# A change to a kernel

A Trainium2 kernel in raw Bass. Each change is traced through the code before it is run; then its result is given, and at the end why.

## The inputs

The reference program's inputs, by name, type and shape:

~~~text
x: float32 [4, 256, 256]
fside_BxSxS_0: float32 [4, 256, 256]
cond_512: float32 [4, 64]
L0_cond_w: float32 [256]
L0_cond_u: float32 [256]
L0_ffn_w_router: float32 [256]
L0_ffn_wq: float32 [256, 2048]
L0_ffn_bq: float32 [2048]
L0_ffn_wk: float32 [256, 1024]
L0_ffn_bk: float32 [1024]
L0_ffn_wv: float32 [256, 1024]
L0_ffn_bv: float32 [1024]
L0_ffn_wo: float32 [2048, 256]
L0_ffn_w_gate: float32 [256, 1024]
L0_ffn_w_up: float32 [256, 1024]
L0_ffn_w_down: float32 [1024, 256]
L0_ffn_ln1_w: float32 [256]
L0_ffn_ln2_w: float32 [256]
L1_cond_w: float32 [256]
L1_cond_u: float32 [256]
L1_ffn_gate_w: float32 [256, 64]
L1_ffn_bias: float32 [64]
L1_ffn_w_gate: float32 [64, 256, 96]
L1_ffn_w_up: float32 [64, 256, 96]
L1_ffn_w_down: float32 [64, 96, 256]
L1_ffn_ws_gate: float32 [256, 96]
L1_ffn_ws_up: float32 [256, 96]
L1_ffn_ws_down: float32 [96, 256]
L2_cond_w: float32 [256]
L2_cond_u: float32 [256]
L2_ffn_gate_w: float32 [8, 256]
L2_ffn_w_up: float32 [704, 256]
L2_ffn_w_gate: float32 [704, 256]
L2_ffn_w_down: float32 [256, 704]
L2_ffn_up_A: float32 [8, 16, 256]
L2_ffn_up_B: float32 [8, 704, 16]
L2_ffn_gate_A: float32 [8, 16, 256]
L2_ffn_gate_B: float32 [8, 704, 16]
L2_ffn_down_A: float32 [8, 16, 704]
L2_ffn_down_B: float32 [8, 256, 16]
L3_cond_w: float32 [256]
L3_cond_u: float32 [256]
L3_ffn_w_gating: float32 [2, 256, 1024]
L3_ffn_w_linear: float32 [1024, 256]
~~~

## The kernel

This version passes the check below. Parts that the changes do not touch are left out, as marked.

~~~python
from contextlib import ExitStack
import numpy as np
import concourse.bass as bass
import concourse.mybir as mybir
F32, BF16, U32, I32, I16 = (mybir.dt.float32, mybir.dt.bfloat16, mybir.dt.uint32, mybir.dt.int32, mybir.dt.int16)
ALU = mybir.AluOpType
ACT = mybir.ActivationFunctionType
AX = mybir.AxisListType
P = 128
B, T, C = 4, 256, 256
N = B * T
CT = C // P
NT = N // P
TD = 64
LAYERS = 4
CHUNK = 512
NCH = N // CHUNK
TOP = T // 8
HD, NH, NKV = 128, 16, 8
QK = NH + NKV
F0 = 1024
F0T = F0 // P
PICKED = -3e38
NOWHERE = 3e38
E1, K1, F1, G1, KG1 = 64, 6, 96, 8, 4
CAP = 2 * (2 * 128 * K1 // E1)
SLOTS = E1 * CAP
ST = SLOTS // P
GE = 8
NG = E1 // GE
GS = GE * CAP
GT = GS // P
ROW = C + E1
XRING = 12
LOW = -1e30
E2, R2, H2 = 8, 16, 704
H2T = (H2 + P - 1) // P
H2W = [min(P, H2 - i * P) for i in range(H2T)]
F3 = 1024
F3T = F3 // P
# ... lines 41 to 43 left out
K_ID, K_IOTA, K_DESC = 0, P, P + N
K_CAUS = K_DESC + N
K_TAB = K_CAUS + P
TABW = 192
K_JM = K_TAB + 2 * TABW
K_BB = K_JM + TOP
K_EM = K_BB + 1
K_W = K_EM + ST * E1
V_W, V_U, V_WR, V_LN1, V_LN2 = 0, 8, 16, 18, 20
V_TINY, V_CAP = 22, 23
V_N = 24
EUK_MAX = float(np.exp(np.float32(30.0)))
DEN_MIN = 1e-8
def build(nc, I, out):
    ctx = ExitStack()
    with ctx:
        def sb(name, shape, dt=F32):
            return ctx.enter_context(nc.sbuf_tensor(name, shape, dt))
        sems = {}
        def S(name):
            if name not in sems:
                sems[name] = ctx.enter_context(nc.semaphore(name))
            return sems[name]
        xT, kT, ekT, ekvT, cT = (sb(n, [P, CT, N]) for n in ("xT", "kT", "ekT", "ekvT", "cT"))
        ratio = [sb(f"ratio{i}", [P, CT, N]) for i in range(2)]
# ... lines 69 to 72 left out
        vecs = sb("vecs", [P, V_N])
        tsum, tf, dsc, nosc = (sb(n, [P, B]) for n in ("tsum", "tf", "dsc", "nosc"))
        dw = sb("dw", [P, 2 * LAYERS])
        dec = sb("dec", [P, 2 * LAYERS, B])
        AC = 25780
        arena = sb("arena", [P, AC])
        bank = [ctx.enter_context(nc.psum_tensor(f"bank{i}", [P, CHUNK], F32)) for i in range(8)]
        scratch = nc.dram_tensor("token_rows", [N + 1, ROW], F32, kind="Internal").ap()
        slotd = nc.dram_tensor("slot_tokens", [E1, CAP], F32, kind="Internal").ap()
        ident = const[:, K_ID:K_ID + P]
        iota = const[:, K_IOTA:K_IOTA + N]
# ... lines 84 to 86 left out
        jmask = const[:, K_JM:K_JM + TOP]
        bbase = const[:, K_BB:K_BB + 1]
        emask = const[:, K_EM:K_EM + ST * E1].rearrange("p (t e) -> p t e", e=E1)
        def at(off, *dims, rows=P):
            n = int(np.prod(dims))
            assert off + n <= AC, (off, dims)
            v = arena[0:rows, off:off + n]
            if len(dims) == 2:
                v = v.rearrange("p (a b) -> p a b", b=dims[1])
            if len(dims) == 3:
                v = v.rearrange("p (a b c) -> p a b c", b=dims[1], c=dims[2])
            return v
# ... lines 99 to 106 left out
        su0 = at(o, F0T, P); hm0 = at(o + 1024, F0T, P); o += 3072
        rot_a, rot_b = at(o, CHUNK), at(o + 512, CHUNK); o += 1024
        spread4 = at(o - 1024, P, rows=B)
        vtok = at(o, NKV, HD); o += 1024
        qkT = at(o, QK, P); oT0 = at(o, NH, P); o += 3072
        bias8 = at(o, 512, rows=8); o += 512
        xs, xn, ao, x1, dl, sq = (at(o + i * C, C) for i in range(6)); o += 6 * C
        hT0 = h2T0 = at(o, CT, P); o += CT * P
        cs = at(o, TABW); o += TABW
        wbat = at(o, CT, B * B); o += CT * B * B
        scr = at(o, T, rows=B); top4 = at(o + 256, TOP, rows=B); m8a = at(o + 288, 8, rows=B)
        vsel = at(o + 296, TOP); o += 352
# ... lines 119 to 121 left out
        GW = GE * (2 * CT * F1 + C)
# ... lines 123 to 125 left out
        xg = at(o, XRING, ROW)
        sc1, sb1, tm1, mk1, w1 = (at(o + i * 512, NT, E1) for i in range(5))
        hi4, lo4 = at(o + 2560, 64, 4), at(o + 2816, 64, 4)
        hi2, mi2, lo2 = (at(o + 3072 + 128 * i, 64, 2) for i in range(3)); o += XRING * ROW
        xgT = [at(o + 768 * i, CT, GS) for i in range(2)]; ctok1 = at(o, NT, C); o += 1536
        outT1 = at(o, CT, GS); o += 768
        st1 = [at(o + GT * N // 2 * i, GT * N // 2).bitcast(BF16).rearrange("p (t n) -> p t n", n=N) for i in range(2)]
        o += GT * N
        PW = 3 * GT * C // 2
        part1 = [at(o, PW).bitcast(BF16).rearrange("p (s t c) -> p s t c", s=3, t=GT)]; val1 = at(o, N, rows=E1); o += 1536
        sg1, h1 = at(o, GS, rows=F1), at(o + GS, GS, rows=F1); zrow = at(o, ROW, rows=1); o += 2 * GS
        shg, shh = at(o, N, rows=F1), at(o + N, N, rows=F1); wsel = at(o, ST // 2, E1)
        part1.append(at(o + ST // 2 * E1, PW).bitcast(BF16).rearrange("p (s t c) -> p s t c", s=3, t=GT)); o += 2 * N
        gw1 = at(o, CT, E1); o += CT * E1
        wsg, wsu = at(o, CT, F1), at(o + CT * F1, CT, F1); o += 2 * CT * F1
        wsd = at(o, C, rows=F1); o += C
        bias1 = at(o, E1); o += E1
        outw = at(o, GT, C)
        gs1, m8b = at(o, NT, G1), at(o + 64, NT, 8); o += 256
        gmk, gpn = at(o + 256, 64), at(o + 320, 64); o += 384
        m8c = at(o, NT, 8); o += 192
# ... lines 147 to 149 left out
        tokf, toki, wslot = at(o, ST), at(o + ST, ST), at(o + 2 * ST, ST); o += 3 * ST
# ... lines 151 to 155 left out
        wdn2, adn, bdn = at(5120, H2T, C), at(6656, H2T, P), at(7424, C)
        wg3 = at(7680, CT * F3).bitcast(BF16).rearrange("p (a b) -> p a b", a=CT)
        o = 10240
        zu, zg = at(o, N), at(o + N, N); lbuf = [at(o + 512 * i, 512) for i in range(8)]; o += 4096
        mt2, cw2 = at(o - 2048, N, rows=2 + 2 * E2), at(o - 1024, N, rows=2)
        spread2 = at(o + 2 * N, 2, P, rows=2 + 2 * E2)
        m1b, m2b, c1b, c2b = (at(o + N * i, N) for i in range(4)); o += 4 * N
        zu1, zud, zg1, zgd = (at(o + N * i, N) for i in range(4)); o += 4 * N
        lg2, v82, i82, i82f = (at(o + 64 * i, NT, E2) for i in range(4)); o += 256
        oh2 = at(o, NT, 2 + 2 * E2); o += NT * (2 + 2 * E2)
        s2 = at(o, 16, rows=2); gw2 = at(o + 16, CT, E2); o += 32
        wl3 = at(o, F3T * C // 2).bitcast(BF16).rearrange("p (a b) -> p a b", b=C); o += F3T * C // 2
        assert o <= AC, o
        c8 = wA[:, 0, :].bitcast(BF16).rearrange("p (a b) -> p a b", a=CT)
        mg3, tmp3 = wB, wD
        low3 = wA[:, 1, :].bitcast(BF16).rearrange("p (a b) -> p a b", a=CT)
        nan3 = ekvT[:, 1, 0:CHUNK].bitcast(BF16).rearrange("p (a b) -> p a b", a=CT)
        def pair3(t, ct, off):
            return t[:, ct, off:off + CHUNK].bitcast(BF16).rearrange("p (a b) -> p a b", a=2)
# ... lines 175 to 182 left out
        def l2bufs(it):
            return lbuf[0], lbuf[1], lbuf[3 + (it % 2)], lbuf[2], lbuf[5 + (it % 2)], lbuf[7]
# ... lines 185 to 207 left out
            def experts(g):
                if g >= 2:
                    sp.wait_ge(S("ffn1_done"), g - 1)
                r = ring[g % 2]
                e = slice(g * GE, (g + 1) * GE)
                sp.dma_start(r["g"], I["w_gate1"][:, e, :]).then_inc(S(f"ring{g % 2}_in"), 16)
                sp.dma_start(r["u"], I["w_up1"][:, e, :]).then_inc(S(f"ring{g % 2}_in"), 16)
                sp.dma_start(r["d"], I["w_down1"][:, e, :]).then_inc(S(f"ring{g % 2}_in"), 16)
# ... lines 216 to 251 left out
        def _(pool):
            steps = [0]
            def step(ins):
                steps[0] += 1
                ins.then_inc(S("pool_step"), 1)
                pool.wait_ge(S("pool_step"), steps[0])
# ... lines 258 to 268 left out
            for t in range(ST):
                if t >= XRING:
                    pool.wait_ge(S("xgT_done"), (t - XRING) // GT + 1)
                    pool.wait_ge(S("wslot_ready"), 1)
                g.indirect_dma_start(xg[:, t % XRING, :], None, scratch[:, :],
                                     bass.IndirectOffsetOnAxis(ap=toki[:, t:t + 1].bitcast(U32), axis=0)
                                     ).then_inc(S(f"gather{t // GT % 4}"), 16)
# ... lines 276 to 292 left out
        def _(act):
            steps = [0]
            def step(ins):
                steps[0] += 1
                ins.then_inc(S("act_step"), 1)
                act.wait_ge(S("act_step"), steps[0])
            s = nc.scalar
            def euk(l):
                for ct in range(CT):
                    u = vecs[:, V_U + 2 * l + ct:V_U + 2 * l + ct + 1]
                    if l == 0:
                        s.activation(ratio[1][:, ct, :], kT[:, ct, :], ACT.Exp, bias=u).then_inc(S("euk_ready"), 1)
                    else:
                        act.wait_ge(S("den_summed"), CT * (l - 1) + ct + 1)
                        s.activation(wD[:, ct, :], kT[:, ct, :], ACT.Exp, bias=u).then_inc(S("euk_ready"), 1)
            def guess_log(l):
                act.wait_ge(S("den_ready"), l)
                s.activation(ratio[l % 2][:], wC[:], ACT.Ln, bias=vecs[:, V_TINY:V_TINY + 1]).then_inc(S("guess_step"), 1)
            def guess_cut(l):
                act.wait_ge(S("guess_step"), 2 * l + 1)
                s.activation(ratio[l % 2][:], ratio[l % 2][:], ACT.Relu, bias=vecs[:, V_CAP:V_CAP + 1]).then_inc(S("guess_step"), 1)
            def guess_exp(l):
                act.wait_ge(S("guess_step"), 2 * l + 2)
                s.activation(ratio[l % 2][:], ratio[l % 2][:], ACT.Exp, bias=vecs[:, V_CAP:V_CAP + 1],
                             scale=-1.0).then_inc(S("guess_ready"), 1)
            def gate(l):
                for ct in range(CT):
                    if l == 0:
                        act.wait_ge(S("x_in"), 16)
                    else:
                        act.wait_ge(S(f"x{l}_ready"), 2 * ct + 2)
                    s.activation(cT[:, ct, :], xT[:, ct, :], ACT.Sigmoid).then_inc(S("sig_ready"), 1)
            def gate3(ch):
                cc = slice(ch * CHUNK, (ch + 1) * CHUNK)
                act.wait_ge(S("x3_ready"), 2 * ch + 2)
                s.activation(cT[:, :, cc], xT[:, :, cc], ACT.Sigmoid).then_inc(S("sig3_ready"), 1)
# ... lines 329 to 338 left out
            for j in range(4):
                ct, ch = divmod(j, NCH)
                act.wait_ge(S("den0_done"), j + 1)
                last = s.activation(ratio[0][:, ct, ch * CHUNK:(ch + 1) * CHUNK], bank[j][:], ACT.Ln, bias=vecs[:, V_TINY:V_TINY + 1])
            last.then_inc(S("guess_step"), 1)
            guess_cut(0)
            guess_exp(0)
            for j in range(4):
                act.wait_ge(S("ctr0_done"), j + 1)
# ... lines 348 to 354 left out
            act.wait_ge(S("score0_ready"), 1)
            s.activation(col0[:, 8:9], col0[:, 2:3], ACT.Sigmoid).then_inc(S("gate0_ready"), 1)
            guess_log(1)
            guess_cut(1)
            guess_exp(1)
            for j in range(2):
                act.wait_ge(S("qkv_done"), 7 + j)
# ... lines 362 to 390 left out
                s.copy(shh[:, j * CHUNK:(j + 1) * CHUNK], bank[j][0:F1, :]).then_inc(S("shu_read"), 1)
            euk(2)
            guess_log(2)
            guess_cut(2)
            guess_exp(2)
            for g in range(NG):
                for ct in range(CT):
                    act.wait_ge(S("xgT_done"), g + 1)
                    if g >= 2:
                        act.wait_ge(S("gu1_done"), g - 1)
                    s.copy(xgT[g % 2][:, ct, :], bank[6 + ct][:, 0:GS]).then_inc(S("xgT_ready"), 1)
                if g == 4:
                    euk(3)
                if g == 6:
                    guess_log(3)
                if g == 7:
                    guess_cut(3)
                    guess_exp(3)
                act.wait_ge(S("gu1_done"), g + 1)
                if g >= 1:
                    act.wait_ge(S("h1_ready"), g)
                s.activation(sg1, bank[4][0:F1, 0:GS], ACT.Silu).then_inc(S("sg1_ready"), 1)
                for ct in range(CT):
                    act.wait_ge(S("ffn1_done"), g + 1)
                    if g >= 1:
                        act.wait_ge(S("outtr_done"), g)
                    s.copy(outT1[:, ct, :], bank[6 + ct][:, 0:GS]).then_inc(S("outT_ready"), 1)
            gate(2)
            for i in range(4):
                z, j = divmod(i, 2)
                act.wait_ge(S("z2_done"), i + 1)
# ... lines 422 to 460 left out
        def _(dve):
            steps = [0]
            def step(ins):
                steps[0] += 1
                ins.then_inc(S("dve_step"), 1)
                dve.wait_ge(S("dve_step"), steps[0])
            v = nc.vector
            def back(buf, ct, b, lo, hi):
                return buf[:, ct, b * T + lo:b * T + hi][:, ::-1]
            def both_ways(l, ct, b, fwd, bwd, x):
                d = dec[:, 2 * l + ct, b:b + 1].to_broadcast([P, T])
                v.tensor_tensor_scan(fwd[:, ct, b * T:(b + 1) * T], d, x[:, ct, b * T:(b + 1) * T], 0.0, ALU.mult, ALU.add)
                return v.tensor_tensor_scan(back(bwd, ct, b, 0, T - 1), back(x, ct, b, 1, T), d[:, 0:T - 1], 0.0, ALU.add, ALU.mult)
            def last_tokens(bwd):
                v.memset(bwd[:].rearrange("p c (b t) -> p c b t", b=B)[:, :, :, T - 1], 0.0)
            def den_scans(l, ct, b):
                both_ways(l, ct, b, wC, wD, ekT).then_inc(S("den_scans"), 1)
            def num_scans(l, ct, b):
                both_ways(l, ct, b, wA, wB, ekvT).then_inc(S("num_scans"), 1)
            def den_sum(l, ct):
                dve.wait_ge(S("den_scans"), 8 * l + 4 * ct + 4)
                v.tensor_tensor(wC[:, ct, :], wC[:, ct, :], wD[:, ct, :], ALU.add).then_inc(S("den_summed"), 1)
            def den(l, ct):
                dve.wait_ge(S("euk_ready"), CT * l + ct + 1)
                dve.wait_ge(S("den_summed"), CT * (l - 1) + ct + 1)
                last = v.scalar_tensor_tensor(wC[:, ct, :], wD[:, ct, :], EUK_MAX, wC[:, ct, :], ALU.min, ALU.add)
                if ct == CT - 1:
                    last.then_inc(S("den_ready"), 1)
            def num_sum(l, ct):
                dve.wait_ge(S("num_scans"), 8 * l + 4 * ct + 4)
                v.tensor_tensor(wA[:, ct, :], wA[:, ct, :], wB[:, ct, :], ALU.add).then_inc(S("quot_terms"), 1)
            def num_own(l, ct):
                v.scalar_tensor_tensor(wD[:, ct, :], wD[:, ct, :], EUK_MAX, kT[:, ct, :], ALU.min, ALU.mult).then_inc(S("num_own"), 1)
            def num(l, ct):
                dve.wait_ge(S("num_own"), CT * l + ct + 1)
                dve.wait_ge(S("quot_terms"), 3 * CT * (l - 1) + ct + 1)
                v.tensor_tensor(wA[:, ct, :], wA[:, ct, :], wD[:, ct, :], ALU.add).then_inc(S("quot_terms"), 1)
            def newton(l, ct):
                y, t = ratio[l % 2][:, ct, :], wC[:, ct, :]
                dve.wait_ge(S("guess_ready"), l + 1)
                step(v.scalar_tensor_tensor(t, t, DEN_MIN, y, ALU.max, ALU.mult))
                v.scalar_tensor_tensor(t, t, -2.0, y, ALU.add, ALU.mult).then_inc(S("quot_terms"), 1)
            def quotient(l):
                dve.wait_ge(S("quot_terms"), 3 * CT * l)
                for b in range(B):
                    last = v.scalar_tensor_tensor(ratio[l % 2][:, :, b * T:(b + 1) * T], wA[:, :, b * T:(b + 1) * T],
                                                  nosc[:, b:b + 1], wC[:, :, b * T:(b + 1) * T], ALU.mult, ALU.mult)
                last.then_inc(S("ratio_ready"), 1)
            def cond(l):
                dve.wait_ge(S("ratio_ready"), l)
                for ct in range(CT):
                    dve.wait_ge(S("sig_ready"), 2 * l + ct + 1)
                    v.tensor_tensor(cT[:, ct, :], cT[:, ct, :], ratio[l % 2][:, ct, :], ALU.mult).then_inc(S("c_ready"), 1)
# ... lines 514 to 589 left out
            def sumsq(x, c):
                step(v.tensor_tensor(sq, x, x, ALU.mult))
                step(v.reduce_sum(col0[:, c:c + 1], sq, AX.X))
                v.tensor_scalar(col0[:, c:c + 1], col0[:, c:c + 1], 1.0 / C, 1e-6, ALU.mult, ALU.add).then_inc(S("ssq0"), 1)
# ... lines 594 to 737 left out
            dve.wait_ge(S("slotT_done"), 1)
            step(v.tensor_scalar(tokf, bank[4][:, 0:ST], -1.0, float(N), ALU.mult, ALU.add))
            v.tensor_copy(toki.bitcast(U32), tokf).then_inc(S("toki_ready"), 1)
            def slot_weights(h):
                for t in range(4):
                    dve.wait_ge(S(f"gather{t}"), 16 * GT * (h + 1))
                if h == 0:
                    dve.wait_ge(S("shdown_done"), 1)
                step(v.tensor_tensor(wsel, xg[:, :, C:ROW], emask[:, h * XRING:(h + 1) * XRING, :], ALU.mult))
                v.reduce_sum(wslot[:, h * XRING:(h + 1) * XRING], wsel, AX.X).then_inc(S("wslot_ready"), 1)
                dve.wait_ge(S("wslot_ready"), h + 1)
            dve.wait_ge(S("gather0"), 16 * GT)
            for ct in range(CT):
                for b in range(B):
                    num_scans(2, ct, b)
            slot_weights(0)
            for g in range(NG):
                if g == 4:
                    slot_weights(1)
                dve.wait_ge(S("sg1_ready"), g + 1)
                if g >= 1:
                    dve.wait_ge(S("ffn1_done"), g)
                v.tensor_tensor(h1, sg1, bank[5][0:F1, 0:GS], ALU.mult).then_inc(S("h1_ready"), 1)
                if g >= 2:
                    dve.wait_ge(S("scat1_done"), (g - 1) * GT)
                for t in range(GT):
                    i = g * GT + t
                    v.tensor_scalar(st1[g % 2][:, t, :], iota, tokf[:, i:i + 1], None, ALU.is_equal).then_inc(S("st1_ready"), 1)
                if g == 0:
                    num_sum(2, 0)
                    num_sum(2, 1)
                    num_own(2, 0)
                if g == 1:
                    newton(2, 0)
                    newton(2, 1)
                if g == 2:
                    dve.wait_ge(S("ratio_ready"), 2)
                    last_tokens(wD)
                    den_scans(3, 0, 0)
                    den_scans(3, 0, 1)
                    den_scans(3, 0, 2)
                if g == 3:
                    den_scans(3, 1, 2)
                    den_scans(3, 1, 3)
                    den_sum(3, 0)
                if g == 4:
                    num_scans(3, 0, 2)
                    num_scans(3, 0, 3)
                    num_scans(3, 1, 0)
                if g == 5:
                    den(3, 0)
                    den(3, 1)
                if g == 6:
                    num_own(3, 0)
                    num_own(3, 1)
                dve.wait_ge(S("outtr_done"), g + 1)
                for t0, t1_, bk in ((0, 2, 4), (2, 3, 5)):
                    n = t1_ - t0
                    i = g * GT + t0
                    v.tensor_tensor(outw[:, t0:t1_, :], bank[bk][:, 0:n * C].rearrange("p (a c) -> p a c", a=n),
                                    wslot[:, i:i + n].unsqueeze(2).to_broadcast([P, n, C]), ALU.mult).then_inc(S("out1_ready"), 1)
                dve.wait_ge(S("out1_ready"), 2 * g + 2)
                for s_ in range(2):
                    step(v.tensor_copy(part1[g % 2][:, s_, :, :], outw))
                    step(v.tensor_tensor(outw, outw, part1[g % 2][:, s_, :, :], ALU.subtract))
                v.tensor_copy(part1[g % 2][:, 2, :, :], outw).then_inc(S("part1_ready"), 1)
                dve.wait_ge(S("part1_ready"), g + 1)
                if g == 0:
                    num_own(2, 1)
                    num(2, 0)
                    num(2, 1)
                if g == 1:
                    quotient(2)
                if g == 2:
                    den_scans(3, 0, 3)
                    den_scans(3, 1, 0)
                    den_scans(3, 1, 1)
                if g == 3:
                    den_sum(3, 1)
                    num_scans(3, 0, 0)
                    num_scans(3, 0, 1)
                if g == 4:
                    num_scans(3, 1, 1)
                    num_scans(3, 1, 2)
                    num_scans(3, 1, 3)
                if g == 5:
                    num_sum(3, 0)
                    num_sum(3, 1)
                if g == 6:
                    num(3, 0)
                    num(3, 1)
            newton(3, 0)
            newton(3, 1)
            quotient(3)
            for i in range(4):
                ct, ch = divmod(i, 2)
                if i == 0:
                    dve.wait_ge(S("scat1_done"), ST)
                xx = xT[:, ct, ch * CHUNK:(ch + 1) * CHUNK]
                v.tensor_tensor(xx, xx, bank[i][:], ALU.add).then_inc(S("x2_ready"), 1)
            cond(2)
            dve.wait_ge(S("logit2_done"), 1)
            step(v.tensor_copy(lg2, bank[4][:, 0:NT * E2].rearrange("p (t e) -> p t e", e=E2)))
            for t in range(NT):
# ... lines 842 to 860 left out
            def masks(k):
                for j in range(2):
                    dve.wait_ge(S("mb2_done"), 2 * k + j + 1)
                    v.tensor_scalar((m1b, m2b)[k][:, j * CHUNK:(j + 1) * CHUNK], bank[4 + 2 * k + j][:], 2.0, None,
                                    ALU.mult).then_inc(S("mb2_ready"), 1)
                dve.wait_ge(S("mb2_ready"), 2 * k + 2)
# ... lines 867 to 938 left out
            def out3(ch):
                for ct in range(CT):
                    dve.wait_ge(S("y3_ready"), 2 * ch + ct + 1)
                    if ch:
                        dve.wait_ge(S(f"stored{ct}"), 16)
                    v.tensor_tensor(r3[ct], xT[:, ct, ch * CHUNK:(ch + 1) * CHUNK], y3[ct], ALU.add).then_inc(S("out_ready"), 1)
# ... lines 945 to 965 left out
        def _(pe):
            mm, tr = nc.tensor.matmul, nc.tensor.transpose
            def tokens_to_rows(banks, layer):
                for i in range(NT):
                    bk = bank[banks[i // 2]]
                    for ct in range(CT):
                        o_ = (i % 2) * C + ct * P
                        last = tr(bk[:, o_:o_ + P], cT[:, ct, i * P:(i + 1) * P], ident)
                    if i % 2:
                        last.then_inc(S(f"ctr{layer}_done"), 1)
# ... lines 976 to 1014 left out
            def rows_to_channels(n):
                pe.wait_ge(S("xn_ready"), n + 1)
                for ct in range(CT):
                    last = tr(bank[6][:, ct * P:(ct + 1) * P], xn[:, ct * P:(ct + 1) * P], ident)
                last.then_inc(S("xnT_done"), 1)
# ... lines 1020 to 1112 left out
            def rows_in(g):
                pe.wait_ge(S(f"gather{g % 4}"), 16 * GT * (g // 4 + 1))
                if g == 0:
                    pe.wait_ge(S("v48_ready"), 1)
                else:
                    pe.wait_ge(S("outT_ready"), 2 * g)
                for t in range(GT):
                    i = g * GT + t
                    for ct in range(CT):
                        last = tr(bank[6 + ct][:, t * P:(t + 1) * P], xg[:, i % XRING, ct * P:(ct + 1) * P], ident)
                last.then_inc(S("xgT_done"), 1)
            def gate_up(g):
                r = ring[g % 2]
                pe.wait_ge(S(f"ring{g % 2}_in"), 48 * (g // 2 + 1))
                pe.wait_ge(S("xgT_ready"), 2 * g + 2)
                if g == 0:
                    pe.wait_ge(S("toki_ready"), 1)
                    pe.wait_ge(S("shg_ready"), 2)
                else:
                    pe.wait_ge(S("out1_ready"), 2 * g)
                for bk, w in ((4, r["g"]), (5, r["u"])):
                    for e in range(GE):
                        for ct in range(CT):
                            last = mm(bank[bk][0:F1, e * CAP:(e + 1) * CAP], w[:, e, ct * F1:(ct + 1) * F1],
                                      xgT[g % 2][:, ct, e * CAP:(e + 1) * CAP], start=(ct == 0), stop=(ct == CT - 1))
                last.then_inc(S("gu1_done"), 1)
            def down(g):
                r = ring[g % 2]
                pe.wait_ge(S("h1_ready"), g + 1)
                for e in range(GE):
                    for ct in range(CT):
                        last = mm(bank[6 + ct][:, e * CAP:(e + 1) * CAP], r["d"][:, e, ct * P:(ct + 1) * P],
                                  h1[:, e * CAP:(e + 1) * CAP], start=True, stop=True)
                last.then_inc(S("ffn1_done"), 1)
            def rows_out(g):
                pe.wait_ge(S("outT_ready"), 2 * g + 2)
                for t in range(GT):
                    for ct in range(CT):
                        last = tr(bank[4 + t // 2][:, (t % 2) * C + ct * P:(t % 2) * C + (ct + 1) * P],
                                  outT1[:, ct, t * P:(t + 1) * P], ident)
                last.then_inc(S("outtr_done"), 1)
            def scatter(g, t):
                i = g * GT + t
                pe.wait_ge(S("st1_ready"), i + 1)
                pe.wait_ge(S("part1_ready"), g + 1)
                for ct in range(CT):
                    for s_ in range(3):
                        for ch in range(NCH):
                            last = mm(bank[2 * ct + ch][:], part1[g % 2][:, s_, t, ct * P:(ct + 1) * P],
                                      st1[g % 2][:, t, ch * CHUNK:(ch + 1) * CHUNK], start=False, stop=(i == ST - 1 and s_ == 2))
                last.then_inc(S("scat1_done"), 1)
            rows_in(0)
            for g in range(NG):
                gate_up(g)
                if g:
                    scatter(g - 1, 0)
                    scatter(g - 1, 1)
                down(g)
                if g:
                    scatter(g - 1, 2)
                rows_out(g)
                if g < NG - 1:
                    rows_in(g + 1)
            for t in range(GT):
                scatter(NG - 1, t)
            pe.wait_ge(S("c_ready"), 4)
            pe.wait_ge(S("gw2_in"), 16)
            for i in range(NT):
                for ct in range(CT):
                    last = mm(bank[4][:, i * E2:(i + 1) * E2], cT[:, ct, i * P:(i + 1) * P], gw2[:, ct, :],
                              start=(ct == 0), stop=(ct == CT - 1))
            last.then_inc(S("logit2_done"), 1)
# ... lines 1185 to 1203 left out
            def weights_to_rows():
                pe.wait_ge(S("cw2_ready"), 1)
                for i in range(4):
                    k, j = divmod(i, 2)
                    pe.wait_ge(S("mb2_ready"), i + 1)
                    mm(bank[4 + i][:], ident[0:2, k:k + 1].to_broadcast([2, P]), cw2[:, j * CHUNK:(j + 1) * CHUNK],
                       start=True, stop=True).then_inc(S("cb2_done"), 1)
# ... lines 1211 to 1247 left out
            NI = NCH * H2T
# ... lines 1249 to 1265 left out
            def gu3(it):
                ch, f = divmod(it, F3T)
                cc = slice(ch * CHUNK, (ch + 1) * CHUNK)
                pe.wait_ge(S("c8_ready"), ch + 1)
                if it >= 2:
                    pe.wait_ge(S("u3_ready"), it - 1)
                for bk, o_ in ((bank[2 * (it % 2)], 0), (bank[2 * (it % 2) + 1], F3)):
                    for ct in range(CT):
                        last = mm(bk[:], wg3[:, ct, o_ + f * P:o_ + (f + 1) * P], c8[:, ct, cc], start=(ct == 0), stop=(ct == CT - 1))
                last.then_inc(S("gu3_done"), 1)
            def down3(pair):
                ch, p = divmod(pair, F3T // 2)
                pe.wait_ge(S("q3_ready"), pair + 1)
                for h in range(2):
                    f = 2 * p + h
                    for ct in range(CT):
                        last = mm(bank[4 + 2 * ch + ct][:], wl3[:, f, ct * P:(ct + 1) * P], q3[pair % 2][:, h, :],
                                  start=(f == 0), stop=(f == F3T - 1))
                last.then_inc(S("down3_done"), 1)
# ... lines 1285 to 1308 left out
def kernel(**inp):
# ... lines 1310 to 1312 left out
    def halves(w):
        return np.ascontiguousarray(w.reshape(-1, P, w.shape[1]).transpose(1, 0, 2))
    def cols(v):
        return v.reshape(CT, P).T
# ... lines 1317 to 1348 left out
    for name, x in arr.items():
        maps["in_" + name] = np.ascontiguousarray(x)
        aps[name] = nc.dram_tensor("in_" + name, list(x.shape), mybir.dt.from_np(x.dtype), kind="ExternalInput").ap()
    out = nc.dram_tensor("out_x", [P, CT, N], F32, kind="ExternalOutput").ap()
# ... lines 1353 to 1357 left out
~~~

## The check

Each version is built for the chip and then run in the instruction-level simulator with its race detector on. The run must end, and the outputs must be finite and agree with the reference within bounds. A version can fail by a data race, a semaphore race, a deadlock, NaN or inf, wrong values, a read of memory that it has not written, or a refusal by the build. The simulator fills memory that was never written with NaN and refuses most reads of bytes that still belong to an earlier tile.

## Change 1, to the kernel above

~~~diff
--- before.py
+++ after.py
@@ -3,6 +3,7 @@
 import concourse.bass as bass
 import concourse.mybir as mybir
 F32, BF16, U32, I32, I16 = (mybir.dt.float32, mybir.dt.bfloat16, mybir.dt.uint32, mybir.dt.int32, mybir.dt.int16)
+F32R = mybir.dt.float32r
 ALU = mybir.AluOpType
 ACT = mybir.ActivationFunctionType
 AX = mybir.AxisListType
@@ -32,6 +33,7 @@
 GT = GS // P
 ROW = C + E1
 XRING = 12
+RRING = 4
 LOW = -1e30
 E2, R2, H2 = 8, 16, 704
 H2T = (H2 + P - 1) // P
@@ -74,8 +76,13 @@
         tsum, tf, dsc, nosc = (sb(n, [P, B]) for n in ("tsum", "tf", "dsc", "nosc"))
         dw = sb("dw", [P, 2 * LAYERS])
         dec = sb("dec", [P, 2 * LAYERS, B])
-        AC = 25780
+        AC, A2 = 20660, 5120
         arena = sb("arena", [P, AC])
+        early = nc.sbuf_tensor("early", [P, A2], F32)
+        arena2 = early.__enter__()
+        early.__exit__(None, None, None)
+        onehot1 = sb("onehot1", [P, GT, N], F32R)
+        rows1 = sb("rows1", [P, RRING, 2, C], F32R)
         bank = [ctx.enter_context(nc.psum_tensor(f"bank{i}", [P, CHUNK], F32)) for i in range(8)]
         scratch = nc.dram_tensor("token_rows", [N + 1, ROW], F32, kind="Internal").ap()
         slotd = nc.dram_tensor("slot_tokens", [E1, CAP], F32, kind="Internal").ap()
@@ -87,10 +94,11 @@
         jmask = const[:, K_JM:K_JM + TOP]
         bbase = const[:, K_BB:K_BB + 1]
         emask = const[:, K_EM:K_EM + ST * E1].rearrange("p (t e) -> p t e", e=E1)
-        def at(off, *dims, rows=P):
+        def at(off, *dims, rows=P, buf=None):
+            buf = arena if buf is None else buf
             n = int(np.prod(dims))
-            assert off + n <= AC, (off, dims)
-            v = arena[0:rows, off:off + n]
+            assert off + n <= (AC if buf is arena else A2), (off, dims)
+            v = buf[0:rows, off:off + n]
             if len(dims) == 2:
                 v = v.rearrange("p (a b) -> p a b", b=dims[1])
             if len(dims) == 3:
@@ -107,12 +115,12 @@
         su0 = at(o, F0T, P); hm0 = at(o + 1024, F0T, P); o += 3072
         rot_a, rot_b = at(o, CHUNK), at(o + 512, CHUNK); o += 1024
         spread4 = at(o - 1024, P, rows=B)
-        vtok = at(o, NKV, HD); o += 1024
-        qkT = at(o, QK, P); oT0 = at(o, NH, P); o += 3072
-        bias8 = at(o, 512, rows=8); o += 512
+        vtok = at(0, NKV, HD, buf=arena2)
+        qkT = at(1024, QK, P, buf=arena2); oT0 = at(1024, NH, P, buf=arena2)
+        bias8 = at(4096, 512, rows=8, buf=arena2)
+        cs = at(4608, TABW, buf=arena2)
         xs, xn, ao, x1, dl, sq = (at(o + i * C, C) for i in range(6)); o += 6 * C
         hT0 = h2T0 = at(o, CT, P); o += CT * P
-        cs = at(o, TABW); o += TABW
         wbat = at(o, CT, B * B); o += CT * B * B
         scr = at(o, T, rows=B); top4 = at(o + 256, TOP, rows=B); m8a = at(o + 288, 8, rows=B)
         vsel = at(o + 296, TOP); o += 352
@@ -126,21 +134,16 @@
         xg = at(o, XRING, ROW)
         sc1, sb1, tm1, mk1, w1 = (at(o + i * 512, NT, E1) for i in range(5))
         hi4, lo4 = at(o + 2560, 64, 4), at(o + 2816, 64, 4)
-        hi2, mi2, lo2 = (at(o + 3072 + 128 * i, 64, 2) for i in range(3)); o += XRING * ROW
+        hi2, mi2, lo2 = (at(o + 3072 + 128 * i, 64, 2) for i in range(3)); zrow = at(o + 3456, ROW, rows=1); o += XRING * ROW
         xgT = [at(o + 768 * i, CT, GS) for i in range(2)]; ctok1 = at(o, NT, C); o += 1536
-        outT1 = at(o, CT, GS); o += 768
-        st1 = [at(o + GT * N // 2 * i, GT * N // 2).bitcast(BF16).rearrange("p (t n) -> p t n", n=N) for i in range(2)]
-        o += GT * N
-        PW = 3 * GT * C // 2
-        part1 = [at(o, PW).bitcast(BF16).rearrange("p (s t c) -> p s t c", s=3, t=GT)]; val1 = at(o, N, rows=E1); o += 1536
-        sg1, h1 = at(o, GS, rows=F1), at(o + GS, GS, rows=F1); zrow = at(o, ROW, rows=1); o += 2 * GS
-        shg, shh = at(o, N, rows=F1), at(o + N, N, rows=F1); wsel = at(o, ST // 2, E1)
-        part1.append(at(o + ST // 2 * E1, PW).bitcast(BF16).rearrange("p (s t c) -> p s t c", s=3, t=GT)); o += 2 * N
+        outT1, outw = at(o, CT, GS), at(o, GT, C); o += 768
+        shg, shh = at(o, N, rows=F1), at(o + N, N, rows=F1)
+        val1 = at(o, N, rows=E1); wsel = at(o + N, GT, E1); o += 2 * N
+        sg1, h1 = at(o, GS, rows=F1), at(o + GS, GS, rows=F1)
         gw1 = at(o, CT, E1); o += CT * E1
         wsg, wsu = at(o, CT, F1), at(o + CT * F1, CT, F1); o += 2 * CT * F1
         wsd = at(o, C, rows=F1); o += C
         bias1 = at(o, E1); o += E1
-        outw = at(o, GT, C)
         gs1, m8b = at(o, NT, G1), at(o + 64, NT, 8); o += 256
         gmk, gpn = at(o + 256, 64), at(o + 320, 64); o += 384
         m8c = at(o, NT, 8); o += 192
@@ -156,15 +159,16 @@
         wdn2, adn, bdn = at(5120, H2T, C), at(6656, H2T, P), at(7424, C)
         wg3 = at(7680, CT * F3).bitcast(BF16).rearrange("p (a b) -> p a b", a=CT)
         o = 10240
-        zu, zg = at(o, N), at(o + N, N); lbuf = [at(o + 512 * i, 512) for i in range(8)]; o += 4096
-        mt2, cw2 = at(o - 2048, N, rows=2 + 2 * E2), at(o - 1024, N, rows=2)
+        zu, zg = at(o, N), at(o + N, N); o += 2 * N
+        lbuf = [at(512 * i, 512, buf=arena2) for i in range(8)]
+        mt2, cw2 = at(2048, N, rows=2 + 2 * E2, buf=arena2), at(3072, N, rows=2, buf=arena2)
         spread2 = at(o + 2 * N, 2, P, rows=2 + 2 * E2)
         m1b, m2b, c1b, c2b = (at(o + N * i, N) for i in range(4)); o += 4 * N
         zu1, zud, zg1, zgd = (at(o + N * i, N) for i in range(4)); o += 4 * N
-        lg2, v82, i82, i82f = (at(o + 64 * i, NT, E2) for i in range(4)); o += 256
+        lg2, v82, i82, i82f = (at(4736 + 64 * i, NT, E2) for i in range(4))
         oh2 = at(o, NT, 2 + 2 * E2); o += NT * (2 + 2 * E2)
         s2 = at(o, 16, rows=2); gw2 = at(o + 16, CT, E2); o += 32
-        wl3 = at(o, F3T * C // 2).bitcast(BF16).rearrange("p (a b) -> p a b", b=C); o += F3T * C // 2
+        wl3 = at(4096, F3T * C // 2, buf=arena2).bitcast(BF16).rearrange("p (a b) -> p a b", b=C)
         assert o <= AC, o
         c8 = wA[:, 0, :].bitcast(BF16).rearrange("p (a b) -> p a b", a=CT)
         mg3, tmp3 = wB, wD
@@ -269,7 +273,7 @@
             for t in range(ST):
                 if t >= XRING:
                     pool.wait_ge(S("xgT_done"), (t - XRING) // GT + 1)
-                    pool.wait_ge(S("wslot_ready"), 1)
+                    pool.wait_ge(S("wslot_ready"), (t - XRING) // GT + 1)
                 g.indirect_dma_start(xg[:, t % XRING, :], None, scratch[:, :],
                                      bass.IndirectOffsetOnAxis(ap=toki[:, t:t + 1].bitcast(U32), axis=0)
                                      ).then_inc(S(f"gather{t // GT % 4}"), 16)
@@ -308,11 +312,12 @@
             def guess_log(l):
                 act.wait_ge(S("den_ready"), l)
                 s.activation(ratio[l % 2][:], wC[:], ACT.Ln, bias=vecs[:, V_TINY:V_TINY + 1]).then_inc(S("guess_step"), 1)
-            def guess_cut(l):
-                act.wait_ge(S("guess_step"), 2 * l + 1)
-                s.activation(ratio[l % 2][:], ratio[l % 2][:], ACT.Relu, bias=vecs[:, V_CAP:V_CAP + 1]).then_inc(S("guess_step"), 1)
+            def guess_cut(l, ct):
+                act.wait_ge(S("guess_step"), 3 * l + 1)
+                s.activation(ratio[l % 2][:, ct, :], ratio[l % 2][:, ct, :], ACT.Relu,
+                             bias=vecs[:, V_CAP:V_CAP + 1]).then_inc(S("guess_step"), 1)
             def guess_exp(l):
-                act.wait_ge(S("guess_step"), 2 * l + 2)
+                act.wait_ge(S("guess_step"), 3 * l + 3)
                 s.activation(ratio[l % 2][:], ratio[l % 2][:], ACT.Exp, bias=vecs[:, V_CAP:V_CAP + 1],
                              scale=-1.0).then_inc(S("guess_ready"), 1)
             def gate(l):
@@ -322,6 +327,12 @@
                     else:
                         act.wait_ge(S(f"x{l}_ready"), 2 * ct + 2)
                     s.activation(cT[:, ct, :], xT[:, ct, :], ACT.Sigmoid).then_inc(S("sig_ready"), 1)
+            def gate2():
+                for i in range(4):
+                    ct, ch = divmod(i, 2)
+                    cc = slice(ch * CHUNK, (ch + 1) * CHUNK)
+                    act.wait_ge(S("x2_ready"), i + 1)
+                    s.activation(cT[:, ct, cc], xT[:, ct, cc], ACT.Sigmoid).then_inc(S("sig_ready"), 1)
             def gate3(ch):
                 cc = slice(ch * CHUNK, (ch + 1) * CHUNK)
                 act.wait_ge(S("x3_ready"), 2 * ch + 2)
@@ -341,7 +352,8 @@
                 act.wait_ge(S("den0_done"), j + 1)
                 last = s.activation(ratio[0][:, ct, ch * CHUNK:(ch + 1) * CHUNK], bank[j][:], ACT.Ln, bias=vecs[:, V_TINY:V_TINY + 1])
             last.then_inc(S("guess_step"), 1)
-            guess_cut(0)
+            guess_cut(0, 0)
+            guess_cut(0, 1)
             guess_exp(0)
             for j in range(4):
                 act.wait_ge(S("ctr0_done"), j + 1)
@@ -355,7 +367,8 @@
             act.wait_ge(S("score0_ready"), 1)
             s.activation(col0[:, 8:9], col0[:, 2:3], ACT.Sigmoid).then_inc(S("gate0_ready"), 1)
             guess_log(1)
-            guess_cut(1)
+            guess_cut(1, 0)
+            guess_cut(1, 1)
             guess_exp(1)
             for j in range(2):
                 act.wait_ge(S("qkv_done"), 7 + j)
@@ -391,31 +404,46 @@
                 s.copy(shh[:, j * CHUNK:(j + 1) * CHUNK], bank[j][0:F1, :]).then_inc(S("shu_read"), 1)
             euk(2)
             guess_log(2)
-            guess_cut(2)
+            guess_cut(2, 0)
+            guess_cut(2, 1)
             guess_exp(2)
-            for g in range(NG):
+            def rows_in(g):
                 for ct in range(CT):
                     act.wait_ge(S("xgT_done"), g + 1)
                     if g >= 2:
                         act.wait_ge(S("gu1_done"), g - 1)
                     s.copy(xgT[g % 2][:, ct, :], bank[6 + ct][:, 0:GS]).then_inc(S("xgT_ready"), 1)
+            rows_in(0)
+            for g in range(NG):
+                act.wait_ge(S("gu1_done"), g + 1)
+                if g >= 1:
+                    act.wait_ge(S("h1_ready"), g)
+                s.activation(sg1, bank[4][0:F1, 0:GS], ACT.Silu).then_inc(S("sg1_ready"), 1)
                 if g == 4:
                     euk(3)
                 if g == 6:
                     guess_log(3)
+                    guess_cut(3, 0)
                 if g == 7:
-                    guess_cut(3)
+                    guess_cut(3, 1)
                     guess_exp(3)
-                act.wait_ge(S("gu1_done"), g + 1)
-                if g >= 1:
-                    act.wait_ge(S("h1_ready"), g)
-                s.activation(sg1, bank[4][0:F1, 0:GS], ACT.Silu).then_inc(S("sg1_ready"), 1)
                 for ct in range(CT):
                     act.wait_ge(S("ffn1_done"), g + 1)
                     if g >= 1:
-                        act.wait_ge(S("outtr_done"), g)
+                        act.wait_ge(S("rows1_ready"), GT * g)
                     s.copy(outT1[:, ct, :], bank[6 + ct][:, 0:GS]).then_inc(S("outT_ready"), 1)
-            gate(2)
+                if g < NG - 1:
+                    rows_in(g + 1)
+                for t in range(GT):
+                    i = g * GT + t
+                    act.wait_ge(S("outtr_done"), g + 1)
+                    act.wait_ge(S("wslot_ready"), g + 1)
+                    if i >= RRING:
+                        act.wait_ge(S("scat1_done"), i - RRING + 1)
+                    row = bank[4 + t // 2][:, (t % 2) * C:(t % 2 + 1) * C]
+                    s.activation(rows1[:, i % RRING, 0, :], row, ACT.Copy, scale=wslot[:, i:i + 1])
+                    s.activation(outw[:, t, :], row, ACT.Copy, scale=wslot[:, i:i + 1]).then_inc(S("outw_ready"), 1)
+            gate2()
             for i in range(4):
                 z, j = divmod(i, 2)
                 act.wait_ge(S("z2_done"), i + 1)
@@ -738,104 +766,103 @@
             dve.wait_ge(S("slotT_done"), 1)
             step(v.tensor_scalar(tokf, bank[4][:, 0:ST], -1.0, float(N), ALU.mult, ALU.add))
             v.tensor_copy(toki.bitcast(U32), tokf).then_inc(S("toki_ready"), 1)
-            def slot_weights(h):
-                for t in range(4):
-                    dve.wait_ge(S(f"gather{t}"), 16 * GT * (h + 1))
-                if h == 0:
-                    dve.wait_ge(S("shdown_done"), 1)
-                step(v.tensor_tensor(wsel, xg[:, :, C:ROW], emask[:, h * XRING:(h + 1) * XRING, :], ALU.mult))
-                v.reduce_sum(wslot[:, h * XRING:(h + 1) * XRING], wsel, AX.X).then_inc(S("wslot_ready"), 1)
-                dve.wait_ge(S("wslot_ready"), h + 1)
+            def slot_weights(g):
+                dve.wait_ge(S(f"gather{g % 4}"), 16 * GT * (g // 4 + 1))
+                i = g * GT
+                step(v.tensor_tensor(wsel, xg[:, i % XRING:i % XRING + GT, C:ROW], emask[:, i:i + GT, :], ALU.mult))
+                v.reduce_sum(wslot[:, i:i + GT], wsel, AX.X).then_inc(S("wslot_ready"), 1)
+                dve.wait_ge(S("wslot_ready"), g + 1)
+            def slot_onehot(g, t):
+                i = g * GT + t
+                if g >= 1:
+                    dve.wait_ge(S("scat1_done"), i - GT + 1)
+                v.tensor_scalar(onehot1[:, t, :], iota, tokf[:, i:i + 1], None, ALU.is_equal).then_inc(S("onehot1_ready"), 1)
+            def slot_rest(g, t):
+                i = g * GT + t
+                dve.wait_ge(S("outw_ready"), i + 1)
+                v.tensor_tensor(rows1[:, i % RRING, 1, :], outw[:, t, :], rows1[:, i % RRING, 0, :].bitcast(F32),
+                                ALU.subtract).then_inc(S("rows1_ready"), 1)
             dve.wait_ge(S("gather0"), 16 * GT)
             for ct in range(CT):
                 for b in range(B):
                     num_scans(2, ct, b)
-            slot_weights(0)
+            dve.wait_ge(S("shdown_done"), 1)
             for g in range(NG):
-                if g == 4:
-                    slot_weights(1)
                 dve.wait_ge(S("sg1_ready"), g + 1)
                 if g >= 1:
                     dve.wait_ge(S("ffn1_done"), g)
                 v.tensor_tensor(h1, sg1, bank[5][0:F1, 0:GS], ALU.mult).then_inc(S("h1_ready"), 1)
-                if g >= 2:
-                    dve.wait_ge(S("scat1_done"), (g - 1) * GT)
-                for t in range(GT):
-                    i = g * GT + t
-                    v.tensor_scalar(st1[g % 2][:, t, :], iota, tokf[:, i:i + 1], None, ALU.is_equal).then_inc(S("st1_ready"), 1)
+                slot_onehot(g, 0)
+                slot_weights(g)
                 if g == 0:
                     num_sum(2, 0)
                     num_sum(2, 1)
                     num_own(2, 0)
                 if g == 1:
                     newton(2, 0)
-                    newton(2, 1)
                 if g == 2:
+                    quotient(2)
                     dve.wait_ge(S("ratio_ready"), 2)
                     last_tokens(wD)
                     den_scans(3, 0, 0)
-                    den_scans(3, 0, 1)
-                    den_scans(3, 0, 2)
                 if g == 3:
+                    den_scans(3, 1, 0)
+                    den_scans(3, 1, 1)
                     den_scans(3, 1, 2)
-                    den_scans(3, 1, 3)
-                    den_sum(3, 0)
                 if g == 4:
+                    num_scans(3, 0, 0)
+                    num_scans(3, 0, 1)
                     num_scans(3, 0, 2)
-                    num_scans(3, 0, 3)
-                    num_scans(3, 1, 0)
                 if g == 5:
                     den(3, 0)
                     den(3, 1)
+                    num_scans(3, 1, 2)
                 if g == 6:
                     num_own(3, 0)
                     num_own(3, 1)
-                dve.wait_ge(S("outtr_done"), g + 1)
-                for t0, t1_, bk in ((0, 2, 4), (2, 3, 5)):
-                    n = t1_ - t0
-                    i = g * GT + t0
-                    v.tensor_tensor(outw[:, t0:t1_, :], bank[bk][:, 0:n * C].rearrange("p (a c) -> p a c", a=n),
-                                    wslot[:, i:i + n].unsqueeze(2).to_broadcast([P, n, C]), ALU.mult).then_inc(S("out1_ready"), 1)
-                dve.wait_ge(S("out1_ready"), 2 * g + 2)
-                for s_ in range(2):
-                    step(v.tensor_copy(part1[g % 2][:, s_, :, :], outw))
-                    step(v.tensor_tensor(outw, outw, part1[g % 2][:, s_, :, :], ALU.subtract))
-                v.tensor_copy(part1[g % 2][:, 2, :, :], outw).then_inc(S("part1_ready"), 1)
-                dve.wait_ge(S("part1_ready"), g + 1)
+                    num(3, 0)
+                slot_onehot(g, 1)
+                for t in range(GT):
+                    slot_rest(g, t)
+                slot_onehot(g, 2)
                 if g == 0:
                     num_own(2, 1)
                     num(2, 0)
                     num(2, 1)
                 if g == 1:
-                    quotient(2)
+                    newton(2, 1)
                 if g == 2:
+                    den_scans(3, 0, 1)
+                    den_scans(3, 0, 2)
                     den_scans(3, 0, 3)
-                    den_scans(3, 1, 0)
-                    den_scans(3, 1, 1)
                 if g == 3:
+                    den_scans(3, 1, 3)
+                    den_sum(3, 0)
                     den_sum(3, 1)
-                    num_scans(3, 0, 0)
-                    num_scans(3, 0, 1)
                 if g == 4:
+                    num_scans(3, 0, 3)
+                    num_scans(3, 1, 0)
                     num_scans(3, 1, 1)
-                    num_scans(3, 1, 2)
+                if g == 5:
                     num_scans(3, 1, 3)
-                if g == 5:
                     num_sum(3, 0)
                     num_sum(3, 1)
                 if g == 6:
-                    num(3, 0)
                     num(3, 1)
             newton(3, 0)
             newton(3, 1)
-            quotient(3)
             for i in range(4):
                 ct, ch = divmod(i, 2)
-                if i == 0:
-                    dve.wait_ge(S("scat1_done"), ST)
+                dve.wait_ge(S("scat1_done"), ST - 1 + ct)
                 xx = xT[:, ct, ch * CHUNK:(ch + 1) * CHUNK]
                 v.tensor_tensor(xx, xx, bank[i][:], ALU.add).then_inc(S("x2_ready"), 1)
-            cond(2)
+            dve.wait_ge(S("ratio_ready"), 2)
+            for i in range(4):
+                ct, ch = divmod(i, 2)
+                cc = slice(ch * CHUNK, (ch + 1) * CHUNK)
+                dve.wait_ge(S("sig_ready"), 2 * CT + i + 1)
+                v.tensor_tensor(cT[:, ct, cc], cT[:, ct, cc], ratio[0][:, ct, cc], ALU.mult).then_inc(S("c_ready"), 1)
+            quotient(3)
             dve.wait_ge(S("logit2_done"), 1)
             step(v.tensor_copy(lg2, bank[4][:, 0:NT * E2].rearrange("p (t e) -> p t e", e=E2)))
             for t in range(NT):
@@ -1129,8 +1156,10 @@
                     pe.wait_ge(S("toki_ready"), 1)
                     pe.wait_ge(S("shg_ready"), 2)
                 else:
-                    pe.wait_ge(S("out1_ready"), 2 * g)
+                    pe.wait_ge(S("outw_ready"), GT * (g - 1) + 2)
                 for bk, w in ((4, r["g"]), (5, r["u"])):
+                    if g and bk == 5:
+                        pe.wait_ge(S("outw_ready"), GT * g)
                     for e in range(GE):
                         for ct in range(CT):
                             last = mm(bank[bk][0:F1, e * CAP:(e + 1) * CAP], w[:, e, ct * F1:(ct + 1) * F1],
@@ -1151,33 +1180,38 @@
                         last = tr(bank[4 + t // 2][:, (t % 2) * C + ct * P:(t % 2) * C + (ct + 1) * P],
                                   outT1[:, ct, t * P:(t + 1) * P], ident)
                 last.then_inc(S("outtr_done"), 1)
-            def scatter(g, t):
+            def scatter(g, t, ct):
                 i = g * GT + t
-                pe.wait_ge(S("st1_ready"), i + 1)
-                pe.wait_ge(S("part1_ready"), g + 1)
-                for ct in range(CT):
-                    for s_ in range(3):
-                        for ch in range(NCH):
-                            last = mm(bank[2 * ct + ch][:], part1[g % 2][:, s_, t, ct * P:(ct + 1) * P],
-                                      st1[g % 2][:, t, ch * CHUNK:(ch + 1) * CHUNK], start=False, stop=(i == ST - 1 and s_ == 2))
-                last.then_inc(S("scat1_done"), 1)
+                pe.wait_ge(S("onehot1_ready"), i + 1)
+                pe.wait_ge(S("rows1_ready"), i + 1)
+                for part in range(2):
+                    for ch in range(NCH):
+                        last = mm(bank[2 * ct + ch][:], rows1[:, i % RRING, part, ct * P:(ct + 1) * P],
+                                  onehot1[:, t, ch * CHUNK:(ch + 1) * CHUNK], start=False, stop=(i == ST - 1 and part == 1))
+                return last
+            def scatter_tile(g, t):
+                scatter(g, t, 0)
+                scatter(g, t, 1).then_inc(S("scat1_done"), 1)
             rows_in(0)
             for g in range(NG):
                 gate_up(g)
                 if g:
-                    scatter(g - 1, 0)
-                    scatter(g - 1, 1)
+                    scatter_tile(g - 1, 0)
                 down(g)
                 if g:
-                    scatter(g - 1, 2)
-                rows_out(g)
+                    scatter_tile(g - 1, 1)
                 if g < NG - 1:
                     rows_in(g + 1)
-            for t in range(GT):
-                scatter(NG - 1, t)
-            pe.wait_ge(S("c_ready"), 4)
+                rows_out(g)
+                if g:
+                    scatter_tile(g - 1, 2)
+            for ct in range(CT):
+                for t in range(GT):
+                    last = scatter(NG - 1, t, ct)
+                last.then_inc(S("scat1_done"), GT - 1 if ct == 0 else 1)
             pe.wait_ge(S("gw2_in"), 16)
             for i in range(NT):
+                pe.wait_ge(S("c_ready"), 2 + CT + i // 4 + 1)
                 for ct in range(CT):
                     last = mm(bank[4][:, i * E2:(i + 1) * E2], cT[:, ct, i * P:(i + 1) * P], gw2[:, ct, :],
                               start=(ct == 0), stop=(ct == CT - 1))
~~~

### Trace

1. The diff, hunk by hunk.
- `F32R` and `RRING = 4` are added.
- `AC` shrinks to 20660. `early` ([P, 5120] fp32) is entered and exited at once as `arena2`. `onehot1` [P, 3, 1024] and `rows1` [P, 4, 2, 256] are then allocated in F32R.
- `at` gains `buf`. `vtok`, `qkT`, `oT0`, `bias8`, `cs` move to `arena2`.
- Layer 1 layout: `st1` and `part1` go, `outw` shares bytes with `outT1`, and `zrow`, `val1`, `wsel`, `sg1`, `h1` move.
- `lbuf`, `mt2`, `cw2`, `wl3` move to `arena2`, and `lg2` and its neighbours go to `at(4736 + 64 * i, ...)`.
- Pool: the gather waits on `wslot_ready` per group.
- ScalarE: `guess_cut` runs per `ct`, `gate2` is added, `rows_in(g + 1)` moves after the `outT1` copies, and new copies write `rows1` and `outw` (`outw_ready`).
- VectorE: `slot_weights(g)`, `slot_onehot`, `slot_rest`, re-spread scans, and an inline `cond(2)`.
- TensorE: `gate_up` waits on `outw_ready`, `scatter` uses F32R operands, `rows_in(g + 1)` now precedes `rows_out(g)`, and the `c_ready` wait is per tile.

2. Constants. CAP = 2 * (1536 // 64) = 48, ST = 3072 / 128 = 24, GS = 384, GT = 3, NG = 8.

3. Space. `onehot1` is 3072 words and `rows1` is 2048 words, 5120 together, which equals `A2`. 20660 + 5120 = 25780, the old `AC`. The sizes fit an intended alias over the released `early`. The placement and the users of `arena2` lie mostly in left-out lines, so nothing is concluded from them.

4. `guess_step`. Each layer now gives one increment from the log and two from the cuts, 3 in all. `guess_cut(l, ct)` waits for 3l + 1 and `guess_exp` for 3l + 3. Layer 0 reaches 1, 2, 3 and layer 3 reaches 10, 11, 12. The counts agree.

5. Gathers against `wslot_ready`. Gather t = 12 waits for `xgT_done` 1 and `wslot_ready` 1, which cover slots 0 to 2 of `xg`. Gather t = 23 waits for value 4, given by `slot_weights(3)`, the reader of slots 9 to 11. `slot_weights(7)` waits for `gather3` >= 96. This place closes.

6. Can TensorE overwrite banks 6 and 7 under ScalarE? For g = 0 the order is `down(0)`, `rows_in(1)`, `rows_out(0)`. `rows_in(1)` waits for `outT_ready` >= 2, given by both `outT1` copies out of banks 6 and 7. `down(1)` waits for `h1_ready` 2, which follows `gu1_done` 2, which follows `xgT_ready` >= 4. Those waits order both reuses.

7. Is there a cycle through `onehot1`, now a single buffer of three rows? VectorE's iteration g runs `h1`, `slot_onehot(g, 0)`, `slot_weights(g)`, `slot_onehot(g, 1)`, three `slot_rest`, `slot_onehot(g, 2)`.
- g = 1: `slot_onehot(1, 0)` needs `scat1_done` 1 from `scatter_tile(0, 0)`, which needs only iteration 0.
- `slot_onehot(1, 1)` needs value 2 from `scatter_tile(0, 1)`, issued after `down(1)`, whose `h1` is already out.
- `slot_onehot(1, 2)` needs value 3 from `scatter_tile(0, 2)`, issued after `rows_out(1)` with inputs from iteration 0.
- g = 7: the needs are 19, 20, 21, all given inside the loop.
No cycle forms here.

8. The `rows1` ring. ScalarE waits for `scat1_done` >= i − 3 when i >= 4. For g = 1 the values are none, 1, 2; for g = 7 they are 18, 19, 20. Each is given before `rows_out(g)` or in the previous group. `gate_up(g + 1)` waits for `outw_ready` 3g + 2 and 3g + 3, which ScalarE can give without `scatter_tile(g, ·)`. The tail adds 2 and 1 to 21, so the waits for 23 and 24 are met.

9. The `outT1` and `outw` alias. ScalarE writes `outw` after `outtr_done` >= g + 1, when TensorE has finished reading `outT1`. The next `outT1` copy waits for `rows1_ready` >= 3g, when VectorE has finished reading `outw`. Both directions are ordered.

10. The high part in `rows1`. The activation into `rows1[:, i % RRING, 0, :]` carries no increment, and the following one gives `outw_ready`. The Trainium skill's page "PSUM — Partial Sum Buffer" states that the ScalarE queue is strict FIFO. That is issue order, and this read rests on it together with the increment on the following activation. It is met after the steps below in any case.

11. Who last reads bank 4 before `rows_out(g)` writes it? `gate_up(g)` fills bank 4, and `s.activation(sg1, bank[4]...)` reads it. `rows_out(g)` waits for `outT_ready` 2g + 2, which follows `ffn1_done`, `h1_ready` and `sg1_ready`. The `h1` product that reads bank 5 precedes it in the same chain. Banks 4 and 5 are safe.

12. The moved `sg1` and `h1`. The line `sg1, h1 = at(o, GS, rows=F1), at(o + GS, GS, rows=F1)` has no `o +=`. With o as base, `sg1` covers words 0 to 383 and `h1` covers 384 to 767. These overlap `gw1` (0 to 127), `wsg` (128 to 319), `wsu` (320 to 511) and `wsd` (512 to 767). Are those still read when `sg1` and `h1` are written?
- `h1` is written after `dve.wait_ge(S("shdown_done"), 1)`, whose name points to the matmul that reads `wsd`.
- `sg1` of group 0 follows `gu1_done` 1, behind `toki_ready` and `shg_ready` 2, and follows ScalarE's `shh` copies.
The readers are left out, and the printed waits are consistent with safe reuse.

13. `wsel` lies on `shh`. `slot_weights(0)` comes after the `shdown_done` wait. `val1` lies on `shg`, and its writer and the reader of `shg` are left out.

14. Banks 6 and 7 on ScalarE. The `xgT` copy for `ct` = 0 and 1 waits for `xgT_done`, given by the last transpose. `rows_out(g)` meanwhile writes banks 4 and 5 only. In the row copies, t = 0 and 1 read bank 4 and t = 2 reads bank 5, which matches the two `outw_ready` waits in `gate_up`.

15. The tail. `sig_ready` stands at 4 after gates 0 and 1, and `gate2` gives 5 to 8, matching `2 * CT + i + 1`. `c_ready`: the passing wait of 4 after `cond(2)` means 2 before it, so the new increments give 3 to 6 in the order (0,0), (0,1), (1,0), (1,1). Tiles 0 to 3 wait for 5, which covers chunk 0 of both `ct`, and tiles 4 to 7 wait for 6. The totals of `sig_ready` and `c_ready` rise by 2, and any later waits on them are left out.

16. The re-spread scans. At g = 2, `last_tokens(wD)` follows `quotient(2)` and `ratio_ready` 2. `guess_cut(3, 0)` waits for `guess_step` 10. `num(3, 0)` waits for `quot_terms` 13, given by `num_sum(3, 0)` at g = 5. `num_scans(3, 0, 0)` writes `wA` after `ratio_ready` 2. Scan order per `ct` is kept, so the counts 28 and 32 hold.

17. Operand legality. ScalarE and VectorE now write F32R tiles and the matmul reads them. The Trainium skill does not say whether these engines may write that dtype. `start=False` accumulation into banks 0 to 3 is unchanged.

18. Weighing. Every printed semaphore count closes and no cycle appears. The open risks are the unseen `arena2` users, the F32R rules and step 10. The riskiest new access that can be traced is the ScalarE copy into `outT1` over `outw`, closed by `act.wait_ge(S("rows1_ready"), GT * g)`. The forecast is a pass, with moderate confidence.

Verdict before the run: it passes the check (chance of passing: 57 in 100).

### Result

The version passed the check. It also gave the right result on a Trainium2 chip.

## Why change 1 passed

A near version failed with a data race:

~~~text
PsumBankConflict: PSUM bank conflict (core 0): DVE READ(bank4) and the earlier Activation READ(bank4) both use PSUM bank 4, partitions 0-31, and nothing orders them: the earlier instruction is Activation instruction #79 and engine DVE is only synchronized with Activation instructions through #78.
Prior Instruction I-498 : ACT Activation wait:S[wslot_ready]>=1 out=[dt.float32r@rows1_set+512:[[2048, 128], [1, 256]]] in=[dt.float32@bank4_set+256:[[512, 128], [1, 256]], 0, dt.float32@arena_set+20337:[[20660, 128], [1, 1]], 0] func=ActivationFunctionType.Copy  update:S[high1_ready]++1
[cut]
~~~

From that version to this one:

~~~diff
--- before.py
+++ after.py
@@ -137,5 +137,5 @@
         hi2, mi2, lo2 = (at(o + 3072 + 128 * i, 64, 2) for i in range(3)); zrow = at(o + 3456, ROW, rows=1); o += XRING * ROW
         xgT = [at(o + 768 * i, CT, GS) for i in range(2)]; ctok1 = at(o, NT, C); o += 1536
-        outT1 = at(o, CT, GS); o += 768
+        outT1, outw = at(o, CT, GS), at(o, GT, C); o += 768
         shg, shh = at(o, N, rows=F1), at(o + N, N, rows=F1)
         val1 = at(o, N, rows=E1); wsel = at(o + N, GT, E1); o += 2 * N
@@ -431,5 +431,5 @@
                     act.wait_ge(S("ffn1_done"), g + 1)
                     if g >= 1:
-                        act.wait_ge(S("outtr_done"), g)
+                        act.wait_ge(S("rows1_ready"), GT * g)
                     s.copy(outT1[:, ct, :], bank[6 + ct][:, 0:GS]).then_inc(S("outT_ready"), 1)
                 if g < NG - 1:
@@ -441,6 +441,7 @@
                     if i >= RRING:
                         act.wait_ge(S("scat1_done"), i - RRING + 1)
-                    s.activation(rows1[:, i % RRING, 0, :], bank[4 + t // 2][:, (t % 2) * C:(t % 2 + 1) * C], ACT.Copy,
-                                 scale=wslot[:, i:i + 1]).then_inc(S("high1_ready"), 1)
+                    row = bank[4 + t // 2][:, (t % 2) * C:(t % 2 + 1) * C]
+                    s.activation(rows1[:, i % RRING, 0, :], row, ACT.Copy, scale=wslot[:, i:i + 1])
+                    s.activation(outw[:, t, :], row, ACT.Copy, scale=wslot[:, i:i + 1]).then_inc(S("outw_ready"), 1)
             gate2()
             for i in range(4):
@@ -779,7 +780,7 @@
             def slot_rest(g, t):
                 i = g * GT + t
-                dve.wait_ge(S("high1_ready"), i + 1)
-                v.scalar_tensor_tensor(rows1[:, i % RRING, 1, :], bank[4 + t // 2][:, (t % 2) * C:(t % 2 + 1) * C], wslot[:, i:i + 1],
-                                       rows1[:, i % RRING, 0, :].bitcast(F32), ALU.mult, ALU.subtract).then_inc(S("rows1_ready"), 1)
+                dve.wait_ge(S("outw_ready"), i + 1)
+                v.tensor_tensor(rows1[:, i % RRING, 1, :], outw[:, t, :], rows1[:, i % RRING, 0, :].bitcast(F32),
+                                ALU.subtract).then_inc(S("rows1_ready"), 1)
             dve.wait_ge(S("gather0"), 16 * GT)
             for ct in range(CT):
@@ -1156,8 +1157,8 @@
                     pe.wait_ge(S("shg_ready"), 2)
                 else:
-                    pe.wait_ge(S("rows1_ready"), GT * (g - 1) + 2)
+                    pe.wait_ge(S("outw_ready"), GT * (g - 1) + 2)
                 for bk, w in ((4, r["g"]), (5, r["u"])):
                     if g and bk == 5:
-                        pe.wait_ge(S("rows1_ready"), GT * g)
+                        pe.wait_ge(S("outw_ready"), GT * g)
                     for e in range(GE):
                         for ct in range(CT):
~~~

The easiest place to break was the read of banks 4 and 5 after `rows_out(g)`. The Trainium skill's page "PSUM — Partial Sum Buffer" gives the rule: two engines may not use one bank and quadrant at once, even if both only read and touch different columns. The message agrees with it.

In the near version ScalarE copied `bank[4 + t // 2]`, and VectorE's `slot_rest` read the same bank after `high1_ready` >= i + 1. Rows t = 0 and t = 1 both lie in bank 4.

I-498 reads `bank4_set+256`, writes `rows1_set+512` and waits on `wslot_ready` >= 1. That is ring slot 1 (2 × 256 words per slot), so g = 0 and t = 1. The VectorE read is likely `slot_rest(0, 0)`. Its wait for value 1 covers only the t = 0 copy, which fits "through #78" against #79.

In this version ScalarE reads `row` twice, into `rows1` and into `outw`. `slot_rest` subtracts from `outw[:, t, :]` in SBUF and no longer touches PSUM. The original kernel also had a single reader at this point, VectorE.

`gate_up` now waits on `outw_ready`, at `GT * (g - 1) + 2` for bank 4 and `GT * g` for bank 5. `outw` shares its bytes with `outT1`, and `act.wait_ge(S("rows1_ready"), GT * g)` orders that reuse.

The trace in hindsight. No count or order in the trace proved false, but the last sentence of step 10 is unsupported: no later step meets that order, and step 18 lists it as an open risk. No single step decided it: steps 4 to 9 and 14 to 16 closed the counts and orders. No step asked whether two engines read bank 4 together. Step 11 tested only writes after reads, step 14 placed the row copies without noting that `slot_rest` avoids PSUM, and step 18 ranked the `outw` alias as the riskiest access.

Steps 3, 12 and 13, and the starting counts of step 15, rested on left-out lines or on semaphore names.

The result settles that the `arena2` layout and the F32R writes build and give right values, on the chip as well. The race detector accepted the copy without an increment in step 10; the chip result is no general guarantee of that order.

To carry over. When a change splits the evacuation of a PSUM result between ScalarE and VectorE, list which engine reads each bank on each trip. A wait per row does not keep one engine off a bank whose next row the other engine is reading.
